# A change to a kernel

A Trainium2 kernel in raw Bass. Each change is traced through the code before it is run; then its result is given, and at the end why.

## The inputs

From the reference program:

~~~python
kernel_name = 'mk_cond_seq_d2_seqx_r8_97dd11'
~~~

The reference program's inputs, by name, type and shape:

~~~text
x: float32 [16, 128, 144]
cond_1152: float32 [16, 144]
L0_cond_W_qkv: float32 [144, 432]
L0_cond_b_qkv: float32 [432]
L0_cond_W_proj: float32 [144, 144]
L0_cond_b_proj: float32 [144]
L0_cond_W_fc1: float32 [144, 576]
L0_cond_b_fc1: float32 [576]
L0_cond_W_fc2: float32 [576, 144]
L0_cond_b_fc2: float32 [144]
L0_cond_W_ada: float32 [144, 864]
L0_cond_b_ada: float32 [864]
L1_cond_P: float32 [144, 64]
L1_cond_W: float32 [2016, 144]
L1_cond_b: float32 [2016]
~~~

## The kernel

This version passes the check below. Parts that the changes do not touch are left out, as marked.

~~~python
from contextlib import ExitStack
from math import factorial
import concourse.bass as bass
from concourse import mybir
ALU = mybir.AluOpType
ACT = mybir.ActivationFunctionType
AX = mybir.AxisListType
F32 = mybir.dt.float32
BF16 = mybir.dt.bfloat16
I32 = mybir.dt.int32
class Links:
    def __init__(self, eng, sem, apart=None):
        self.eng, self.sem, self.base, self.n, self.apart = eng, sem, 0, 0, apart
    def link(self, ins):
        self.n += 1
        ins.then_inc(self.sem, 1)
        wait(self.eng, self.sem, self.base + self.n, self.apart)
    def mark(self, ins):
        self.n += 1
        ins.then_inc(self.sem, 1)
        return self.n
    def need(self, mark):
        wait(self.eng, self.sem, self.base + mark, self.apart)
    def paired(self, body, per, first, loop_first, loop_last, last):
        for b in range(first, loop_first):
            body(b, b % 2)
        with self.eng.Fori(loop_first // 2, (loop_last + 1) // 2) as i:
            outer_n, outer_base = self.n, self.base
            self.base, self.n = (i - loop_first // 2) * (2 * per) + (outer_base + outer_n), 0
            for parity in range(2):
                body(2 * i + parity, parity)
            assert self.n == 2 * per, self.n
            self.base, self.n = outer_base, outer_n
        self.n += per * (loop_last - loop_first + 1)
        for b in range(loop_last + 1, last + 1):
            body(b, b % 2)
def wait(eng, sem, value, apart=None):
    if isinstance(value, int) and value <= 0:
        return
    eng.wait_ge(sem, value)
    if apart is not None and not isinstance(value, int):
        eng.sem_inc(apart, 1)
def adaln_block_then_rotation(nc, x, cond, W_qkv, b_qkv, W_proj, b_proj, W_fc1, b_fc1, W_fc2, b_fc2,
                              W_ada, b_ada, P, W, bvec, gates_dram, out):
    B, L, C = x.shape
    H = 16
    D = C // H
    FF = W_fc1.shape[1]
    RD = P.shape[1]
    NSK = W.shape[0]
    EPS = 1e-6
    SCALE = float(D) ** -0.5
    C1, C2 = 128, C - 128
    K2 = C2 + 1
    SL = 64
    NP6 = 6 * D
    NC = B // 2
    FK = FF // 128
    FR = FF - 128 * FK
    WP = 126
    WK = NSK // WP
    QB = RD // B
    N_ID, N_ALL, N_FILL = 8, 12, 20
    SQ = 4
    DEG = 12
    THETA = 1.58
    XSQ = 12
    assert B >= DEG + SQ and L == 128 and NSK == RD * (RD - 1) // 2 and WP * WK == NSK and B % 2 == 0
    with ExitStack() as ctx:
        def sb(name, shape, dt=F32):
            return ctx.enter_context(nc.sbuf_tensor(name, shape, dt))
        def sem(name):
            return ctx.enter_context(nc.semaphore(name))
        bank = [ctx.enter_context(nc.psum_tensor(f"bank{i}", [128, 512], F32)) for i in range(8)]
        x_all = sb("x_all", [128, B, C])
# ... lines 76 to 80 left out
        wproj = sb("wproj", [128, 4, C])
        wskew = sb("wskew", [WP, WK, C])
        wskT1, wskT2 = sb("wskT1", [C1, NSK]), sb("wskT2", [K2, NSK])
# ... lines 84 to 91 left out
        headsel = sb("headsel", [128, 2, 8, 128], BF16)
        zeros = sb("zeros", [128, 128])
        hs = sb("hs", [128, 2, 8])
# ... lines 95 to 103 left out
        sT1, sT2 = sb("sT1", [C1, B]), sb("sT2", [K2, B])
# ... lines 105 to 107 left out
        stats = sb("stats", [128, B, 6])
        mv = sb("mv", [128, B, 2])
# ... lines 110 to 116 left out
        QT = [[sb(f"QT{p}{n}", [128, H // 4, 128], BF16) for n in range(2)] for p in range(2)]
        KT = [[sb(f"KT{p}{n}", [128, 2, H // 4, 128], BF16) for n in range(2)] for p in range(2)]
        v144 = sb("v144", [128, C])
        V = [sb(f"V{p}", [128, H, 32]) for p in range(2)]
        nmax = sb("nmax", [128, 2, 8])
        nmr = sb("nmr", [128, 2, 8])
        NM = sb("NM", [128, 2, SL], BF16)
        NMT = sb("NMT", [128, 128], BF16)
        E = sb("E", [128, 4, 4, 128])
        Osb = sb("Osb", [128, 512])
        rsum = sb("rsum", [128, 128])
        ON = sb("ON", [128, 4, 128])
# ... lines 129 to 134 left out
        UT = sb("UT", [128, C])
        U1, U2 = sb("U1", [C1, RD]), sb("U2", [C2, RD])
        ET = sb("ET", [RD, 2, RD])
        PT = sb("PT", [RD, C])
        Z = sb("Z", [128, 3 * RD])
# ... lines 140 to 151 left out
        rowsq = sb("rowsq", [128, NC])
        fro = sb("fro", [128, NC])
        over = sb("over", [128, NC, XSQ])
        nsc = sb("nsc", [128, NC])
        mstep = sb("mstep", [128, NC])
        flag = sb("flag", [1, 2], I32)
        s_ldc, s_lda, s_ldw, s_ldx, s_ldq, s_ldp, s_ldm, s_ldP = (
            sem(n) for n in ("s_ldc", "s_lda", "s_ldw", "s_ldx", "s_ldq", "s_ldp", "s_ldm", "s_ldP"))
        s_gst, s_gld, s_out = sem("s_gst"), sem("s_gld"), sem("s_out")
        o_dve, o_act, o_pool = sem("o_dve"), sem("o_act"), sem("o_pool")
        s_apart = [sem(f"s_apart{i}") for i in range(4)]
        k_id, k_zero, k_all, k_pad, k_fill, k_more = (sem(n) for n in ("k_id", "k_zero", "k_all", "k_pad", "k_fill", "k_more"))
        s_sil, s_sTp, s_sT, s_adaP, s_mod, s_gsb, s_wTp, s_wTd1, s_wTd2, s_vP, s_v = (
            sem(n) for n in ("s_sil", "s_sTp", "s_sT", "s_adaP", "s_mod", "s_gsb", "s_wTp", "s_wTd1", "s_wTd2", "s_vP", "s_v"))
        s_LP, s_L, s_LTp, s_B, s_rsq, s_frp, s_anyp, s_flag = (
            sem(n) for n in ("s_LP", "s_L", "s_LTp", "s_B", "s_rsq", "s_frp", "s_anyp", "s_flag"))
        s_Bs, s_ck, s_typ, s_Y, s_X, s_Xp, s_xsp, s_xs, s_xd, s_R = (
            sem(n) for n in ("s_Bs", "s_ck", "s_typ", "s_Y", "s_X", "s_Xp", "s_xsp", "s_xs", "s_xd", "s_R"))
        s_Gp, s_Z, s_var1, s_rstd1, s_var2, s_rstd2 = (
            sem(n) for n in ("s_Gp", "s_Z", "s_var1", "s_rstd1", "s_var2", "s_rstd2"))
# ... lines 172 to 183 left out
        def slot(h):
            g, p = h // 2, h % 2
            return g, p, 2 * (g // 4) + p, g % 4
        def head(q, i):
            return 2 * (4 * (q // 2) + i) + q % 2
        def within(b, first, last):
            return not isinstance(b, int) or first <= b <= last
        def normalizing(b):
            return within(b, -2, B - 3)
        def prepares(b):
            return within(b, -1, B - 2)
        def scoring(b):
            return within(b, 0, B - 1)
        def weighing(b):
            return within(b, 1, B)
        def closing(b):
            return within(b, 2, B + 1)
        ATTENTION = (-2, 2, DEG - 1, B + 1)
        MLP = (-2, 4, B - 3, B + 2)
        def only(b, step):
            return isinstance(b, int) and b == step
        def term(b):
            return within(b, 2, DEG)
        def squaring(b):
            return isinstance(b, int) and DEG + 2 <= b < DEG + 2 + SQ
        def parts_of(stack, first, n, step):
            slots = stack[:, :, 0:NP6].rearrange("p h (s d) -> p h s d", d=D)
            return slots[:, :, first:first + (n - 1) * step + 1:step, :]
        PLACES = (((0, 3, 1), (3, 2, 2), (4, 1, 1)), ((2, 3, 1), (0, 2, 5), (1, 1, 1)))
        def heads_of(t, which):
            return t[:, which, :].rearrange("p (h a d) -> p h a d", h=H, a=1)
        block = ctx.enter_context(nc.Block())
        @block.sync
        def _(sp):
            sp.dma_start(cond_sb[:, :], cond).then_inc(s_ldc, 16)
            wv = W.rearrange("(k p) c -> p k c", p=WP)
            for n in range(4):
                sp.dma_start(wskew[:, 4 * n:4 * n + 4, :], wv[:, 4 * n:4 * n + 4, :]).then_inc(s_ldw, 16)
            sp.dma_start(wskT2[C2:K2, :], bvec.rearrange("(a n) -> a n", a=1)).then_inc(s_ldw, 16)
            xv = x.rearrange("b t c -> t b c")
            for n in range(4):
                sp.dma_start(x_all[:, 4 * n:4 * n + 4, :], xv[:, 4 * n:4 * n + 4, :]).then_inc(s_ldx, 16)
            sp.dma_start(wfc1a[:, :], W_fc1[0:C1, :]).then_inc(s_ldm, 16)
            sp.wait_ge(k_pad, 2)
            sp.dma_start(wfc1b[0:C2, :], W_fc1[C1:C, :]).then_inc(s_ldm, 16)
            sp.dma_start(wfc1b[C2:K2, :], b_fc1.rearrange("(a n) -> a n", a=1)).then_inc(s_ldm, 16)
            sp.dma_start(wfc2a[:, :, :], W_fc2[0:128 * FK, :].rearrange("(k p) n -> p k n", p=128)).then_inc(s_ldm, 16)
            sp.dma_start(wfc2b[0:FR, :], W_fc2[128 * FK:FF, :]).then_inc(s_ldm, 16)
            sp.dma_start(wfc2b[FR:FR + 1, :], b_fc2.rearrange("(a n) -> a n", a=1)).then_inc(s_ldm, 16)
            sp.wait_ge(s_gsb, 1)
            sp.dma_start(gates_dram, gates_sb[:, :]).then_inc(s_gst, 16)
            sp.wait_ge(s_gst, 16)
            gd = gates_dram.rearrange("(a b) n -> a (b n)", a=1)
            sp.dma_start(gates[:, :, :].rearrange("p b n -> p (b n)"),
                         gd.to_broadcast([128, B * 2 * C])).then_inc(s_gld, 16)
            def store(b):
                wait(sp, m_out, b + 1)
                sp.dma_start(out[bass.ds(b, 1), :, :].rearrange("a t c -> t (a c)"),
                             x_all[:, bass.ds(b, 1), :].rearrange("p a c -> p (a c)")).then_inc(s_out, 16)
            store(0)
            with sp.Fori(1, B) as b:
                store(b)
            sp.wait_ge(s_out, 16 * B)
        @block.gpsimd
        def _(pool):
            lk = Links(pool, o_pool, s_apart[0])
            link = lk.link
            made = {}
            def make(ins, done):
                made[done] = made.get(done, 0) + 1
                ins.then_inc(done, 1)
                pool.wait_ge(done, made[done])
            def diagonal(t, own=slice(0, 128)):
                size = t.shape[1]
                make(nc.gpsimd.affine_select(out=t, in_=zeros[own, 0:size], compare_op=ALU.not_equal, fill=1.0,
                                             base=0, pattern=[[-1, size]], channel_multiplier=1), k_id)
            def below_diagonal(t, own, fill):
                make(nc.gpsimd.affine_select(out=t, in_=zeros[own, 0:RD], compare_op=ALU.is_ge, fill=fill,
                                             base=0, pattern=[[1, RD]], channel_multiplier=-1), k_id)
# ... lines 263 to 269 left out
            for own in (lo, hi):
                below_diagonal(negmask[own, :], own, -1.0)
            for own in (lo, hi):
                below_diagonal(lower[own, :], own, 1.0)
            make(nc.gpsimd.tensor_copy(identb[:, :], ident[:, :]), k_id)
            assert made[k_id] == N_ID
            pool.wait_ge(k_fill, 1)
            wp = W_proj.rearrange("(a i b d) n -> i a b d n", a=2, i=4, b=2)
            for i in range(4):
                for q in range(4):
                    pool.dma_start(wproj[32 * i:32 * i + D, q, :], wp[i, q // 2, q % 2, :, :]).then_inc(s_ldp, 16)
            pool.dma_start(wproj[D:D + 1, 0, :], b_proj.rearrange("(a n) -> a n", a=1)).then_inc(s_ldp, 16)
            pool.wait_ge(k_fill, N_FILL)
            for p in range(2):
                for n in range(3):
                    make(nc.gpsimd.affine_select(out=hs[:, p, :], in_=hs[:, p, :], compare_op=ALU.not_equal, fill=1.0,
                                                 base=-64 * p - n, pattern=[[-3, 8]], channel_multiplier=1), k_all)
            rows = sumrow[:, :, :].rearrange("p q (i r) -> p q i r", i=4)
            make(nc.gpsimd.affine_select(out=rows, in_=rows, compare_op=ALU.not_equal, fill=1.0, base=0,
                                         pattern=[[-1, 4], [-32, 4], [0, 32]], channel_multiplier=1), k_all)
            make(nc.gpsimd.tensor_copy(headsel[:, :, :, :].rearrange("p a g t -> p (a g) t"),
                                       hs[:, :, :].rearrange("p a (g t) -> p (a g) t", t=1).to_broadcast([128, 16, 128])),
                 k_all)
            for p in range(2):
                for n in range(2):
                    make(nc.gpsimd.memset(KT[p][n][:, :, :, :], 0.0), k_all)
            assert made[k_all] == N_ALL
            def inverse_roots(seen, n, done):
                wait(pool, seen, n, s_apart[0])
                var = mv[:, :, 1:2].rearrange("p b a -> p (b a)")
                link(nc.gpsimd.tensor_scalar(rstd[:, :], var, EPS, None, ALU.add))
                nc.gpsimd.tensor_tensor(rstd[:, :], rstd[:, :], mhalf[:, :], ALU.pow).then_inc(done, 1)
            inverse_roots(s_var1, 1, s_rstd1)
            def rest(b, which, stack):
                wait(pool, s_hi, 2 * b + 1 + which, s_apart[0])
                wait(pool, s_lo, 2 * b, s_apart[0])
                nc.gpsimd.tensor_tensor(heads_of(res, which), heads_of(qk32, which),
                                        parts_of(stack, PLACES[which][0][0], 1, 1), ALU.subtract).then_inc(s_rest, 1)
            def low(b, which, stack):
                wait(pool, s_mid, 2 * b + 1 + which, s_apart[0])
                nc.gpsimd.tensor_tensor(parts_of(stack, *PLACES[which][2]), heads_of(res, which),
                                        parts_of(stack, PLACES[which][1][0], 1, 1), ALU.subtract).then_inc(s_lo, 1)
            def selector(k, n):
                wait(pool, s_Brow, k - 3, s_apart[0])
                nc.gpsimd.tensor_copy(sel[:, n, :], ident[:, bass.ds(k, 1)].to_broadcast([128, 128])).then_inc(s_sel, 1)
            def square_root(k):
                wait(pool, s_Gstep, k + 1, s_apart[0])
                at = bass.ds(k, 1)
                link(nc.gpsimd.tensor_tensor(root[:, at], rec[:, at], mhalf[:, 0:1], ALU.pow))
                nc.gpsimd.tensor_tensor(nroot2[:, at], root[:, at], mtwo[:, :], ALU.mult).then_inc(s_root, 1)
            def masked_column(k):
                wait(pool, s_Bstep, k, s_apart[0])
                nc.gpsimd.tensor_tensor(zm[:, :], Z[:, bass.ds(k + 2 * RD, 1)], negmask[:, bass.ds(k, 1)],
                                        ALU.mult).then_inc(s_zm, 1)
            def coefficient(b):
                nc.gpsimd.tensor_tensor(ckI[:, :], ident[:, :], coef[:, bass.ds(b - 2, 1)].to_broadcast([128, 128]),
                                        ALU.mult).then_inc(s_ck, 1)
            def spread_values(b, parity):
                wait(pool, s_v144, b + 1, s_apart[0])
                wait(pool, s_pv, 4 * b - 4, s_apart[0])
                nc.gpsimd.tensor_copy(V[parity][:, :, 0:D], v144[:, :].rearrange("p (h d) -> p h d", h=H)).then_inc(s_V, 1)
            def added(b):
                wait(pool, s_pr, b + 2, s_apart[0])
                xb = x_all[:, bass.ds(b, 1), :].rearrange("p a c -> p (a c)")
                nc.gpsimd.tensor_tensor(xb, xb, tmp[:, :], ALU.add).then_inc(s_x1, 1)
# ... lines 335 to 355 left out
            lk.paired(attention, QB, *ATTENTION)
            pool.wait_ge(s_Bstep, RD)
            nc.gpsimd.tensor_tensor(dG[:, :], Z[:, 0:RD], eye2[:, :], ALU.mult).then_inc(s_diag, 1)
            nc.gpsimd.tensor_tensor(dB[:, :], Z[:, 2 * RD:3 * RD], eye2[:, :], ALU.mult).then_inc(s_diag, 1)
            pool.wait_ge(s_dred, 2)
            link(nc.gpsimd.tensor_tensor(usc[:, 2:3], usc[:, 0:1], mhalf[:, 0:1], ALU.pow))
            link(nc.gpsimd.tensor_scalar(usc[:, 3:4], usc[:, 1:2], 0.0, -2.0, ALU.is_ge, ALU.mult))
            nc.gpsimd.tensor_scalar(usc[:, 0:1], usc[:, 3:4], 1.0, usc[:, 2:3], ALU.add, ALU.mult).then_inc(s_usc, 1)
            inverse_roots(s_var2, 1, s_rstd2)
        @block.scalar
        def _(act):
            lk = Links(act, o_act)
            link = lk.link
            act.dma_start(wada1[:, :], W_ada[0:C1, :]).then_inc(s_lda, 16)
            act.dma_start(wada2[0:C2, :], W_ada[C1:C, :]).then_inc(s_lda, 16)
            act.dma_start(wada2[C2:K2, :], b_ada.rearrange("(a n) -> a n", a=1)).then_inc(s_lda, 16)
            for p in range(2):
                act.dma_start(p1[:, p, :], P[0:C1, :]).then_inc(s_ldP, 16)
                act.dma_start(p2[:, p, :], P[C1:C, :]).then_inc(s_ldP, 16)
            act.dma_start(wqkv1[:, :], W_qkv[0:C1, :]).then_inc(s_ldq, 16)
            act.wait_ge(k_pad, 1)
            act.dma_start(wqkv2[0:C2, :], W_qkv[C1:C, :]).then_inc(s_ldq, 16)
            act.dma_start(wqkv2[C2:K2, :], b_qkv.rearrange("(a n) -> a n", a=1)).then_inc(s_ldq, 16)
            act.wait_ge(s_ldc, 16)
            nc.scalar.activation(sexp[:, :], cond_sb[:, :], ACT.Exp, scale=-1.0).then_inc(s_sil, 1)
            for n in range(4):
                wait(act, s_wTp, n + 1)
                nc.scalar.activation(wskT1[:, 504 * n:504 * n + 504], bank[2 * (n % 2)][:, 0:504], ACT.Copy).then_inc(s_wTd1, 1)
            for n in range(4):
                wait(act, s_vP, n + 1)
                nc.scalar.activation(v[:, 1 + 504 * n:505 + 504 * n], bank[n][0:B, 0:504], ACT.Copy).then_inc(s_v, 1)
            def evacuated(M, bk, seen, n, done):
                act.wait_ge(seen, n)
                nc.scalar.activation(M[:, :, :].rearrange("p c n -> p (c n)"), bank[bk][:, :], ACT.Copy).then_inc(done, 1)
            def modulated(b, tp, done, free, freed, row, src):
                wait(act, tp, b + 1)
                wait(act, free, freed)
                for t, m, n in ((hT1[:, :], mod1, C1), (hT2[0:C2, :], mod2, C2)):
                    nc.scalar.activation(t, src[0:n, (0 if n == C1 else 128):(128 if n == C1 else 256)], ACT.Identity,
                                         bias=m[:, row, bass.ds(b, 1)], scale=m[:, row + 1, bass.ds(b, 1)]).then_inc(done, 1)
            def attention(b, parity):
                if weighing(b):
                    act.wait_ge(s_nmT, b)
                    wait(act, s_ST, 4 * b - 4)
                    nc.scalar.activation(NMT[:, :], bank[0][:, 256:320].bitcast(BF16), ACT.Copy).then_inc(s_NMT, 1)
                if prepares(b):
                    wait(act, s_qkv, b + 2)
                    wait(act, s_rest, 2 * b + 2)
                    nc.scalar.activation(qk32[:, 0, :], bank[1][:, 0:C], ACT.Copy, scale=SCALE).then_inc(s_qk32, 1)
                    nc.scalar.activation(qk32[:, 1, :], bank[1][:, C:2 * C], ACT.Copy).then_inc(s_qk32, 1)
                if scoring(b):
                    stacks_transposed(b, parity, 1)
                if prepares(b):
                    wait(act, s_QKp, 2 * b + 2)
                    wait(act, s_qk32, 2 * b + 4)
                    for which, stack in enumerate((qs, ks)):
                        place = PLACES[which][0]
                        nc.scalar.activation(parts_of(stack, *place), heads_of(qk32, which).to_broadcast([128, H, place[1], D]),
                                             ACT.Copy).then_inc(s_hi, 1)
                if closing(b):
                    act.wait_ge(s_pv, 4 * b - 4)
                    nc.scalar.activation(Osb[:, :], bank[5][:, :], ACT.Copy).then_inc(s_O, 1)
                if weighing(b):
                    exponentials(b - 1, 0)
                if prepares(b):
                    for which, stack in enumerate((qs, ks)):
                        place = PLACES[which][1]
                        wait(act, s_rest, 2 * b + 3 + which)
                        nc.scalar.activation(parts_of(stack, *place), heads_of(res, which).to_broadcast([128, H, place[1], D]),
                                             ACT.Copy).then_inc(s_mid, 1)
                if weighing(b):
                    exponentials(b - 1, 1)
                if squaring(b):
                    evacuated(Xm, 0, s_Xp, b - DEG - 1, s_X)
                    evacuated(Ym, 2, s_Xp, b - DEG - 1, s_Y)
                if prepares(b):
                    wait(act, s_V, b + 1)
                    nc.scalar.activation(v144[:, :], bank[1][:, 2 * C:3 * C], ACT.Copy).then_inc(s_v144, 1)
                    stacks_transposed(b + 1, 1 - parity, 0)
                if term(b):
# ... lines 436 to 444 left out
            def exponentials(b, q):
                act.wait_ge(s_ST, 4 * b + q + 1)
                wait(act, s_sums, b)
                nc.scalar.activation(E[:, q, :, :].rearrange("p i t -> p (i t)"), bank[4][:, :],
                                     ACT.Exp).then_inc(s_E, 1)
            def stacks_transposed(b, parity, n):
                wait(act, s_QKp, 2 * b + n + 1)
                wait(act, s_ST, 4 * b - 6 + 2 * n)
                nc.scalar.activation(QT[parity][n][:, :, :].rearrange("p g t -> p (g t)"),
                                     bank[2][:, 0:256].bitcast(BF16), ACT.Copy).then_inc(s_QKT, 1)
                for p in range(2):
                    own = slice(64 * p, 64 * p + 64)
                    nc.scalar.activation(KT[parity][n][own, p, :, :].rearrange("p g t -> p (g t)"),
                                         bank[2][own, 256:512].bitcast(BF16), ACT.Copy).then_inc(s_QKT, 1)
            act.wait_ge(s_mod, 4)
            act.wait_ge(k_all, N_ALL)
            act.wait_ge(k_fill, N_FILL)
            lk.paired(attention, 0, *ATTENTION)
            def gelu(b, parity):
                wait(act, m_fc1, b + 1)
                wait(act, m_fc2, b - 1)
                nc.scalar.activation(gT[parity][:, 0:FK, :].rearrange("p k t -> p (k t)"), bank[1][:, :],
                                     ACT.Gelu_apprx_tanh).then_inc(m_gT, 1)
                nc.scalar.activation(gT[parity][0:FR, FK, :], bank[2][0:FR, 0:128], ACT.Gelu_apprx_tanh).then_inc(m_gT, 1)
            def mlp(b, parity):
                if within(b, 0, B - 1):
                    gelu(b, parity)
                if within(b, -1, B - 2):
                    modulated(b + 1, m_xnT, m_hT, m_fc1, b + 1, 2, bank[0])
            lk.paired(mlp, 0, *MLP)
        @block.vector
        def _(dve):
            lk = Links(dve, o_dve)
            link = lk.link
            TT, TS, STT = nc.vector.tensor_tensor, nc.vector.tensor_scalar, nc.vector.scalar_tensor_tensor
            def flat(t):
                return t[:, :, :].rearrange("p c n -> p (c n)")
            def fill(t, value):
                nc.vector.memset(t, value).then_inc(k_fill, 1)
# ... lines 484 to 502 left out
            for k in range(DEG - 1):
                lk.mark(nc.vector.memset(coef[:, k:k + 1], 1.0 / factorial(DEG - 2 - k)))
            dve.wait_ge(k_fill, N_FILL)
            for p in range(2):
                lk.mark(nc.vector.memset(V[p][:, :, D:D + 1], 1.0))
# ... lines 508 to 511 left out
            link(ins)
            dve.wait_ge(k_id, N_ID)
            dve.wait_ge(s_Gp, 1)
            nc.vector.tensor_copy(Z[:, 0:RD], bank[7][:, 0:RD]).then_inc(s_Z, 1)
# ... lines 516 to 522 left out
            dve.wait_ge(s_sTp, 1)
            dve.wait_ge(k_id, N_ID)
            nc.vector.tensor_copy(sT1[:, :], bank[6][0:C1, 0:B]).then_inc(s_sT, 1)
            nc.vector.tensor_copy(sT2[0:C2, :], bank[6][0:C2, B:2 * B]).then_inc(s_sT, 1)
            for n in range(4):
                wait(dve, s_wTp, n + 1)
                nc.vector.tensor_copy(wskT2[0:C2, 504 * n:504 * n + 504],
                                      bank[1 + 2 * (n % 2)][0:C2, 0:504]).then_inc(s_wTd2, 1)
            dve.wait_ge(s_adaP, 1)
            for m, n, o in ((mod1, C1, 0), (mod2, C2, 64)):
                ps = bank[6][0:n, o:o + 4 * B].rearrange("p (k a b) -> p k a b", k=2, a=2)
                mm = m[:, :, :].rearrange("p (k a) b -> p k a b", k=2)
                nc.vector.tensor_copy(mm[:, :, 0, :], ps[:, :, 0, :]).then_inc(s_mod, 1)
                TS(mm[:, :, 1, :], ps[:, :, 1, :], 1.0, None, ALU.add).then_inc(s_mod, 1)
            nc.vector.tensor_copy(gates_sb[:, :], bank[6][0:B, 128:128 + 2 * C]).then_inc(s_gsb, 1)
            dve.wait_ge(s_ldx, 64)
            for b in range(B):
                ins = nc.vector.bn_stats(stats[:, b, :], x_all[:, b, :])
            link(ins)
            for b in range(B):
                ins = nc.vector.bn_aggr(mv[:, b, :], stats[:, b, :])
            ins.then_inc(s_var1, 1)
            link(nc.vector.tensor_copy(eye8[:, :, :], eye2[:, :].rearrange("p (a n) -> p a n", a=1).to_broadcast([128, 8, RD])))
            dve.sem_inc(k_more, 1)
            def triangles():
                dve.wait_ge(s_LP, 1)
                TT(A0[:, :, 0:RD - 1].rearrange("p c i -> p i c"),
                   bank[4][:, 0:(RD - 1) * NC].rearrange("p (i c) -> p i c", c=NC),
                   lower[:, 0:RD - 1].rearrange("p (i a) -> p i a", a=1).to_broadcast([128, RD - 1, NC]),
                   ALU.mult).then_inc(s_L, 1)
            def generator():
                dve.wait_ge(s_LTp, 1)
                link(TT(flat(Bm), flat(A0), bank[6][:, :], ALU.subtract))
                link(TT(flat(A0), flat(Bm), flat(Bm), ALU.mult))
                nc.vector.tensor_reduce(rowsq[:, :], A0[:, :, :], AX.X, ALU.add).then_inc(s_rsq, 1)
# ... lines 558 to 571 left out
            def any_over():
                dve.wait_ge(s_anyp, 1)
                link(nc.vector.tensor_reduce(nsc[0:32, 0:1], bank[6][0:32, NC:2 * NC], AX.X, ALU.add))
                nc.vector.tensor_copy(flag[0:1, 0:1], nsc[0:1, 0:1]).then_inc(s_flag, 1)
                dve.wait_ge(s_flag, 1)
                dve.sem_inc(s_pr, 1)
# ... lines 578 to 600 left out
            def normalized(b, free, done):
                wait(dve, free, b)
                TS(xn[:, :], x_all[:, bass.ds(b, 1), :].rearrange("p a c -> p (a c)"),
                   mv[:, bass.ds(b, 1), 0:1].rearrange("p a c -> p (a c)"), rstd[:, bass.ds(b, 1)],
                   ALU.subtract, ALU.mult).then_inc(done, 1)
# ... lines 606 to 635 left out
            def gated(b):
                dve.wait_ge(s_proj, b + 1)
                TT(tmp[:, :], bank[6][:, 0:C],
                   gates[:, bass.ds(b, 1), 0:C].rearrange("p a c -> p (a c)"), ALU.mult).then_inc(s_pr, 1)
            def statistics(b):
                dve.wait_ge(s_x1, b + 1)
                nc.vector.bn_stats(stats[:, bass.ds(b, 1), :].rearrange("p a c -> p (a c)"),
                                   x_all[:, bass.ds(b, 1), :].rearrange("p a c -> p (a c)")).then_inc(s_st1, 1)
            def reciprocal_sums(b):
                dve.wait_ge(s_sums, b + 1)
                nc.vector.reciprocal(rsum[:, :], bank[6][:, 0:128]).then_inc(s_rsum, 1)
            def divided(b):
                dve.wait_ge(s_O, b + 1)
                dve.wait_ge(s_div, b + 1)
                TT(ON[:, :, :].rearrange("p q t -> p (q t)"), Osb[:, :], bank[6][:, :], ALU.mult).then_inc(s_on, 1)
# ... lines 651 to 679 left out
            def maxima_parts(b):
                dve.wait_ge(s_max, 4 * b + 4)
                wait(dve, s_nmT, b)
                parts = NM[:, :, 0:24].rearrange("p s (g r) -> p s g r", r=3)
                link(nc.vector.tensor_copy(parts[:, :, :, 0], nmax[:, :, :]))
                link(TT(nmr[:, :, :], nmax[:, :, :], parts[:, :, :, 0], ALU.subtract))
                link(nc.vector.tensor_copy(parts[:, :, :, 1], nmr[:, :, :]))
                TT(parts[:, :, :, 2], nmr[:, :, :], parts[:, :, :, 1], ALU.subtract).then_inc(s_nm, 1)
# ... lines 688 to 741 left out
        def _(pe):
            mm = nc.tensor.matmul
            pe.wait_ge(s_ldP, 64)
            pe.wait_ge(k_id, N_ID)
            pe.wait_ge(k_fill, N_FILL)
            def twice(t):
                return t.rearrange("p a n -> p (a n)")
# ... lines 749 to 756 left out
            for n in range(4):
                pe.wait_ge(s_ldw, 80)
                wait(pe, s_wTd1, n - 1)
                wait(pe, s_wTd2, n - 1)
                for j in range(4):
                    pe.transpose(bank[2 * (n % 2)][:, WP * j:WP * j + WP], wskew[:, 4 * n + j, 0:C1], ident[0:WP, 0:WP])
# ... lines 763 to 765 left out
            pe.wait_ge(s_sT, 2)
            pe.wait_ge(s_lda, 48)
            for kind, col in enumerate((0, 1, 3, 4)):
                for o, c0, n in ((0, 0, C1), (64, C1, C2)):
# ... lines 770 to 772 left out
                    mm(dst, wada2[:, cols], sT2[:, :], start=False, stop=True)
            for n, col in enumerate((2, 5)):
                dst = bank[6][0:B, 128 + C * n:128 + C * n + C]
                mm(dst, sT1[:, :], wada1[:, col * C:col * C + C], start=True, stop=False)
                ins = mm(dst, sT2[:, :], wada2[:, col * C:col * C + C], start=False, stop=True)
            ins.then_inc(s_adaP, 1)
            pe.wait_ge(s_wTd1, 4)
            pe.wait_ge(s_wTd2, 4)
            for n in range(4):
                mm(bank[n][0:B, 0:504], sT1[:, :], wskT1[:, 504 * n:504 * n + 504], start=True, stop=False)
                mm(bank[n][0:B, 0:504], sT2[:, :], wskT2[:, 504 * n:504 * n + 504], start=False, stop=True).then_inc(s_vP, 1)
            def both(c):
                for p in range(2):
                    yield slice(64 * p, 64 * p + 64), slice(RD * c, RD * c + RD)
            def product(bk, lhs, rhs):
                for c in range(NC):
                    for own, cols in both(c):
                        ins = mm(bank[bk][own, cols], lhs[own, c, :], rhs[own, c, :], start=True, stop=True)
                return ins
            def windows(first, last):
                for i in range(first, last):
                    at = (RD - 1) * i - i * (i - 1) // 2 - i
                    for p in range(2):
                        ins = mm(bank[4][64 * p:64 * p + RD, NC * i:NC * i + NC], v[:, at:at + RD],
                                 ident[0:B, p:B:2], start=True, stop=True)
                if last == RD - 1:
                    ins.then_inc(s_LP, 1)
            def matrices_T(M, bk, done):
                for c in range(NC):
                    for own, cols in both(c):
                        ins = mm(bank[bk][own, cols], M[own, c, :], eye2[own, :], start=True, stop=True)
                ins.then_inc(done, 1)
            def horner(b):
                pe.wait_ge(s_ck, b - 1)
                pe.wait_ge(s_Y, b - 1)
                wait(pe, s_NMT, b)
                mm(bank[0][:, :], ckI[:, :], eye8[:, :, :].rearrange("p c n -> p (c n)"), start=True, stop=False)
                for c in range(NC):
                    for own, cols in both(c):
                        ins = mm(bank[0][own, cols], Bm[own, c, :], Ym[own, c, :], start=False, stop=(c == NC - 1))
                ins.then_inc(s_typ, 1)
            def squared(b):
                pe.wait_ge(s_X, b - DEG - 1)
                pe.wait_ge(s_Y, b - 2)
                wait(pe, s_NMT, min(b, B))
                wait(pe, s_QKT, min(6 * b + 6, 6 * B))
                product(0, Ym, Xm)
                product(2, Xm, Ym).then_inc(s_Xp, 1)
            def transposed(b, src_ready, done, free, freed):
                wait(pe, src_ready, b + 1)
                wait(pe, free, freed)
                pe.transpose(bank[0][:, 0:128], xn[:, 0:C1], ident[:, :])
                pe.transpose(bank[0][0:C2, 128:256], xn[:, C1:C], ident[:, :]).then_inc(done, 1)
            def qkv(b):
                pe.wait_ge(s_hT, 2 * b + 2)
                wait(pe, s_qk32, 2 * b)
                wait(pe, s_v144, b)
                mm(bank[1][:, 0:3 * C], hT1[:, :], wqkv1[:, :], start=True, stop=False)
                mm(bank[1][:, 0:3 * C], hT2[:, :], wqkv2[:, :], start=False, stop=True).then_inc(s_qkv, 1)
            def stacks_T(b, n):
                wait(pe, s_lo, 2 * b + 2)
                wait(pe, s_QKT, 6 * b + 3 * n)
                for which, stack in enumerate((qs, ks)):
                    for g in range(4):
                        h = 2 * (4 * n + g)
                        at = 256 * which + 64 * g
                        ins = pe.transpose(bank[2][:, at:at + 64].bitcast(BF16),
                                           stack[:, h:h + 2, :].rearrange("p h s -> p (h s)"), identb[:, :])
                ins.then_inc(s_QKp, 1)
            def scores(q, b, parity):
                wait(pe, s_QKT, 6 * b + (2, 3, 5, 6)[q])
                wait(pe, s_max, 4 * b + q)
                for i in range(4):
                    ins = mm(bank[3][:, 128 * i:128 * i + 128], QT[parity][q // 2][:, i, :],
                             KT[parity][q // 2][:, q % 2, i, :], start=True, stop=True)
                ins.then_inc(s_S, 1)
            def scores_T(q, b, parity):
                wait(pe, s_NMT, b + 1)
                wait(pe, s_E, 4 * b + q)
                for i in range(4):
                    dst = bank[4][:, 128 * i:128 * i + 128]
                    mm(dst, KT[parity][q // 2][:, q % 2, i, :], QT[parity][q // 2][:, i, :], start=True, stop=False)
                    ins = mm(dst, headsel[:, q % 2, 4 * (q // 2) + i, :], NMT[:, :], start=False, stop=True)
                ins.then_inc(s_ST, 1)
            def values(q, b, parity):
                wait(pe, s_E, 4 * b + q + 1)
                if q == 0:
                    wait(pe, s_O, b)
                    pe.wait_ge(s_V, b + 1)
                for i in range(4):
                    own, cols = slice(32 * i, 32 * i + 32), slice(128 * q, 128 * q + 128)
                    ins = mm(bank[5][own, cols], V[parity][:, head(q, i), :], E[:, q, i, :], start=True, stop=True)
                ins.then_inc(s_pv, 1)
            def sums(b):
                wait(pe, s_pr, b + 1)
                for q in range(4):
                    for i in range(4):
                        own = slice(32 * i, 32 * i + 32)
                        ins = mm(bank[6][own, 0:128], sumsel[:, q, :], E[:, q, i, :],
                                 start=(q == 0), stop=(q == 3))
                ins.then_inc(s_sums, 1)
            def division(b):
                pe.wait_ge(s_rsum, b + 1)
                for q in range(4):
                    ins = mm(bank[6][:, 128 * q:128 * q + 128], sumrow[:, q, :], rsum[:, :], start=True, stop=True)
                ins.then_inc(s_div, 1)
            def G_row(k, n):
                pe.wait_ge(s_sel, k + 1)
                wait(pe, s_Gstep, k)
                wait(pe, s_Bstep, k - 1)
                mm(bank[7][:, 0:2 * RD], sel[:, n, :], Z[:, 0:2 * RD], start=True, stop=True).then_inc(s_Grow, 1)
            def B_row(k, n):
                wait(pe, s_Bstep, k)
                mm(bank[7][:, 2 * RD:3 * RD], sel[:, n, :], Z[:, 2 * RD:3 * RD], start=True, stop=True).then_inc(s_Brow, 1)
            def projection(b):
                pe.wait_ge(s_on, b + 1)
                for q in range(4):
                    ins = mm(bank[6][:, 0:C], ON[:, q, :], wproj[:, q, :], start=(q == 0), stop=(q == 3))
                ins.then_inc(s_proj, 1)
            def attention(b, parity):
                for q in range(4):
# ... lines 894 to 931 left out
                    if q == 1 and closing(b):
                        division(b - 2)
                    if weighing(b):
                        scores_T(q, b - 1, 1 - parity)
                    if q == 2 and closing(b):
                        projection(b - 2)
                    if only(b, 0):
                        windows(16 * q, min(16 * q + 16, RD - 1))
                    if q == 1 and term(b):
                        horner(b)
                    if q == 1 and only(b, DEG + 1):
                        pe.wait_ge(s_Y, DEG)
                        pe.wait_ge(s_NMT, b)
                        matrices_T(Ym, 0, s_typ)
# ... lines 946 to 950 left out
                    if q == 3 and only(b, 1):
                        pe.wait_ge(s_Bs, 1)
                        mm(bank[6][0:32, NC:2 * NC], ones[:, :], over[:, :, 0], start=True, stop=True).then_inc(s_anyp, 1)
            pe.wait_ge(s_ldq, 48)
            pe.wait_ge(k_all, N_ALL)
            pe.wait_ge(k_more, 1)
            pe.wait_ge(s_v, 4)
            pe.wait_ge(s_Z, 4)
            pe.wait_ge(s_ldp, 16 * 17)
            paired(pe, attention, *ATTENTION)
            pe.wait_ge(s_flag, 1)
            pe.wait_ge(s_X, 1 + SQ)
            pe.wait_ge(s_Y, DEG + SQ)
# ... lines 964 to 992 left out
            def fc1(b):
                wait(pe, m_hT, 2 * b + 2)
                wait(pe, m_gT, 2 * b)
                for k in range(FK + 1):
                    n = 128 if k < FK else FR
                    dst = bank[1][:, 128 * k:128 * k + 128] if k < FK else bank[2][0:FR, 0:128]
                    mm(dst, wfc1a[:, 128 * k:128 * k + n], hT1[:, :], start=True, stop=False)
                    ins = mm(dst, wfc1b[:, 128 * k:128 * k + n], hT2[:, :], start=False, stop=True)
                ins.then_inc(m_fc1, 1)
            def fc2(b, parity):
                wait(pe, m_gT, 2 * b + 2)
                wait(pe, m_x2, b)
                for k in range(FK):
                    mm(bank[3][:, 0:C], gT[parity][:, k, :], wfc2a[:, k, :], start=(k == 0), stop=False)
                mm(bank[3][:, 0:C], gT[parity][0:FR + 1, FK, :], wfc2b[:, :], start=False, stop=True).then_inc(m_fc2, 1)
            def x2_T(b, parity):
                wait(pe, m_x2, b + 1)
                wait(pe, m_xT, 2 * b)
                pe.transpose(bank[4][:, 0:128], x2[parity][:, 0:C1], ident[:, :])
                pe.transpose(bank[4][0:C2, 128:256], x2[parity][:, C1:C], ident[:, :]).then_inc(m_x2T, 1)
            def projected(b):
                wait(pe, m_xT, 2 * b + 2)
                wait(pe, m_zT, b)
                mm(bank[5][0:RD, 0:128], U1[:, :], xT1[:, :], start=True, stop=False)
                mm(bank[5][0:RD, 0:128], U2[:, :], xT2[:, :], start=False, stop=True).then_inc(m_z, 1)
            def rotated(b):
                wait(pe, m_zT, b + 1)
                wait(pe, m_out, b)
                mm(bank[6][:, 0:C], zT[:, :], M_all[:, bass.ds(b, 1), :].rearrange("p a c -> p (a c)"),
                   start=True, stop=True).then_inc(m_rot, 1)
# ... lines 1023 to 1039 left out
def paired(eng, body, *steps):
    Links(eng, None).paired(body, 0, *steps)
_INS = ["x", "cond_1152", "L0_cond_W_qkv", "L0_cond_b_qkv", "L0_cond_W_proj", "L0_cond_b_proj", "L0_cond_W_fc1",
        "L0_cond_b_fc1", "L0_cond_W_fc2", "L0_cond_b_fc2", "L0_cond_W_ada", "L0_cond_b_ada", "L1_cond_P", "L1_cond_W",
        "L1_cond_b"]
def kernel(**inputs):
# ... lines 1046 to 1051 left out
    for name in _INS:
        a = _np.ascontiguousarray(inputs[name])
        arrays[f"in_{name}_dram"] = a
        args.append(nc.dram_tensor(f"in_{name}_dram", a.shape, _mybir.dt.from_np(a.dtype), kind="ExternalInput").ap())
    B, L, C = inputs["x"].shape
    args.append(nc.dram_tensor("gates_dram", (B, 2 * C), _mybir.dt.float32, kind="Internal").ap())
    args.append(nc.dram_tensor("out_dram", (B, L, C), _mybir.dt.float32, kind="ExternalOutput").ap())
# ... lines 1059 to 1062 left out
~~~

## The check

Each version is built for the chip and then run in the instruction-level simulator with its race detector on. The run must end, and the outputs must be finite and agree with the reference within bounds. A version can fail by a data race, a semaphore race, a deadlock, NaN or inf, wrong values, a read of memory that it has not written, or a refusal by the build. The simulator fills memory that was never written with NaN and refuses most reads of bytes that still belong to an earlier tile.

## Change 1, to the kernel above

~~~diff
--- before.py
+++ after.py
@@ -60,7 +60,7 @@
     WP = 126
     WK = NSK // WP
     QB = RD // B
-    N_ID, N_ALL, N_FILL = 8, 12, 20
+    N_ID, N_ALL, N_FILL = 8, 11, 20
     SQ = 4
     DEG = 12
     THETA = 1.58
@@ -160,7 +160,7 @@
         s_gst, s_gld, s_out = sem("s_gst"), sem("s_gld"), sem("s_out")
         o_dve, o_act, o_pool = sem("o_dve"), sem("o_act"), sem("o_pool")
         s_apart = [sem(f"s_apart{i}") for i in range(4)]
-        k_id, k_zero, k_all, k_pad, k_fill, k_more = (sem(n) for n in ("k_id", "k_zero", "k_all", "k_pad", "k_fill", "k_more"))
+        k_id, k_zero, k_all, k_pad, k_fill, k_more, k_head = (sem(n) for n in ("k_id", "k_zero", "k_all", "k_pad", "k_fill", "k_more", "k_head"))
         s_sil, s_sTp, s_sT, s_adaP, s_mod, s_gsb, s_wTp, s_wTd1, s_wTd2, s_vP, s_v = (
             sem(n) for n in ("s_sil", "s_sTp", "s_sT", "s_adaP", "s_mod", "s_gsb", "s_wTp", "s_wTd1", "s_wTd2", "s_vP", "s_v"))
         s_LP, s_L, s_LTp, s_B, s_rsq, s_frp, s_anyp, s_flag = (
@@ -230,6 +230,12 @@
             sp.dma_start(wfc2a[:, :, :], W_fc2[0:128 * FK, :].rearrange("(k p) n -> p k n", p=128)).then_inc(s_ldm, 16)
             sp.dma_start(wfc2b[0:FR, :], W_fc2[128 * FK:FF, :]).then_inc(s_ldm, 16)
             sp.dma_start(wfc2b[FR:FR + 1, :], b_fc2.rearrange("(a n) -> a n", a=1)).then_inc(s_ldm, 16)
+            sp.wait_ge(k_fill, 1)
+            wp = W_proj.rearrange("(a i b d) n -> i a b d n", a=2, i=4, b=2)
+            for i in range(4):
+                for q in range(4):
+                    sp.dma_start(wproj[32 * i:32 * i + D, q, :], wp[i, q // 2, q % 2, :, :]).then_inc(s_ldp, 16)
+            sp.dma_start(wproj[D:D + 1, 0, :], b_proj.rearrange("(a n) -> a n", a=1)).then_inc(s_ldp, 16)
             sp.wait_ge(s_gsb, 1)
             sp.dma_start(gates_dram, gates_sb[:, :]).then_inc(s_gst, 16)
             sp.wait_ge(s_gst, 16)
@@ -273,12 +279,6 @@
                 below_diagonal(lower[own, :], own, 1.0)
             make(nc.gpsimd.tensor_copy(identb[:, :], ident[:, :]), k_id)
             assert made[k_id] == N_ID
-            pool.wait_ge(k_fill, 1)
-            wp = W_proj.rearrange("(a i b d) n -> i a b d n", a=2, i=4, b=2)
-            for i in range(4):
-                for q in range(4):
-                    pool.dma_start(wproj[32 * i:32 * i + D, q, :], wp[i, q // 2, q % 2, :, :]).then_inc(s_ldp, 16)
-            pool.dma_start(wproj[D:D + 1, 0, :], b_proj.rearrange("(a n) -> a n", a=1)).then_inc(s_ldp, 16)
             pool.wait_ge(k_fill, N_FILL)
             for p in range(2):
                 for n in range(3):
@@ -287,9 +287,6 @@
             rows = sumrow[:, :, :].rearrange("p q (i r) -> p q i r", i=4)
             make(nc.gpsimd.affine_select(out=rows, in_=rows, compare_op=ALU.not_equal, fill=1.0, base=0,
                                          pattern=[[-1, 4], [-32, 4], [0, 32]], channel_multiplier=1), k_all)
-            make(nc.gpsimd.tensor_copy(headsel[:, :, :, :].rearrange("p a g t -> p (a g) t"),
-                                       hs[:, :, :].rearrange("p a (g t) -> p (a g) t", t=1).to_broadcast([128, 16, 128])),
-                 k_all)
             for p in range(2):
                 for n in range(2):
                     make(nc.gpsimd.memset(KT[p][n][:, :, :, :], 0.0), k_all)
@@ -378,15 +375,20 @@
             act.dma_start(wqkv2[C2:K2, :], b_qkv.rearrange("(a n) -> a n", a=1)).then_inc(s_ldq, 16)
             act.wait_ge(s_ldc, 16)
             nc.scalar.activation(sexp[:, :], cond_sb[:, :], ACT.Exp, scale=-1.0).then_inc(s_sil, 1)
+            act.wait_ge(k_all, 6)
+            nc.scalar.activation(headsel[:, :, :, :].rearrange("p a g t -> p (a g) t"),
+                                 hs[:, :, :].rearrange("p a (g t) -> p (a g) t", t=1).to_broadcast([128, 16, 128]),
+                                 ACT.Copy).then_inc(k_head, 1)
             for n in range(4):
                 wait(act, s_wTp, n + 1)
                 nc.scalar.activation(wskT1[:, 504 * n:504 * n + 504], bank[2 * (n % 2)][:, 0:504], ACT.Copy).then_inc(s_wTd1, 1)
-            for n in range(4):
-                wait(act, s_vP, n + 1)
-                nc.scalar.activation(v[:, 1 + 504 * n:505 + 504 * n], bank[n][0:B, 0:504], ACT.Copy).then_inc(s_v, 1)
             def evacuated(M, bk, seen, n, done):
                 act.wait_ge(seen, n)
                 nc.scalar.activation(M[:, :, :].rearrange("p c n -> p (c n)"), bank[bk][:, :], ACT.Copy).then_inc(done, 1)
+            def generator_entries(first, last):
+                for n in range(first, last):
+                    wait(act, s_vP, n + 1)
+                    nc.scalar.activation(v[:, 1 + 504 * n:505 + 504 * n], bank[4 + n % 2][0:B, 0:504], ACT.Copy).then_inc(s_v, 1)
             def modulated(b, tp, done, free, freed, row, src):
                 wait(act, tp, b + 1)
                 wait(act, free, freed)
@@ -412,6 +414,8 @@
                         place = PLACES[which][0]
                         nc.scalar.activation(parts_of(stack, *place), heads_of(qk32, which).to_broadcast([128, H, place[1], D]),
                                              ACT.Copy).then_inc(s_hi, 1)
+                if only(b, -1):
+                    generator_entries(0, 2)
                 if closing(b):
                     act.wait_ge(s_pv, 4 * b - 4)
                     nc.scalar.activation(Osb[:, :], bank[5][:, :], ACT.Copy).then_inc(s_O, 1)
@@ -423,6 +427,8 @@
                         wait(act, s_rest, 2 * b + 3 + which)
                         nc.scalar.activation(parts_of(stack, *place), heads_of(res, which).to_broadcast([128, H, place[1], D]),
                                              ACT.Copy).then_inc(s_mid, 1)
+                if only(b, -1):
+                    generator_entries(2, 4)
                 if weighing(b):
                     exponentials(b - 1, 1)
                 if squaring(b):
@@ -528,6 +534,13 @@
                 wait(dve, s_wTp, n + 1)
                 nc.vector.tensor_copy(wskT2[0:C2, 504 * n:504 * n + 504],
                                       bank[1 + 2 * (n % 2)][0:C2, 0:504]).then_inc(s_wTd2, 1)
+                dve.wait_ge(s_ldx, 16 * (n + 1))
+                for b in range(4 * n, 4 * n + 4):
+                    ins = nc.vector.bn_stats(stats[:, b, :], x_all[:, b, :])
+            link(ins)
+            for b in range(B):
+                ins = nc.vector.bn_aggr(mv[:, b, :], stats[:, b, :])
+            ins.then_inc(s_var1, 1)
             dve.wait_ge(s_adaP, 1)
             for m, n, o in ((mod1, C1, 0), (mod2, C2, 64)):
                 ps = bank[6][0:n, o:o + 4 * B].rearrange("p (k a b) -> p k a b", k=2, a=2)
@@ -535,13 +548,6 @@
                 nc.vector.tensor_copy(mm[:, :, 0, :], ps[:, :, 0, :]).then_inc(s_mod, 1)
                 TS(mm[:, :, 1, :], ps[:, :, 1, :], 1.0, None, ALU.add).then_inc(s_mod, 1)
             nc.vector.tensor_copy(gates_sb[:, :], bank[6][0:B, 128:128 + 2 * C]).then_inc(s_gsb, 1)
-            dve.wait_ge(s_ldx, 64)
-            for b in range(B):
-                ins = nc.vector.bn_stats(stats[:, b, :], x_all[:, b, :])
-            link(ins)
-            for b in range(B):
-                ins = nc.vector.bn_aggr(mv[:, b, :], stats[:, b, :])
-            ins.then_inc(s_var1, 1)
             link(nc.vector.tensor_copy(eye8[:, :, :], eye2[:, :].rearrange("p (a n) -> p a n", a=1).to_broadcast([128, 8, RD])))
             dve.sem_inc(k_more, 1)
             def triangles():
@@ -776,11 +782,14 @@
                 mm(dst, sT1[:, :], wada1[:, col * C:col * C + C], start=True, stop=False)
                 ins = mm(dst, sT2[:, :], wada2[:, col * C:col * C + C], start=False, stop=True)
             ins.then_inc(s_adaP, 1)
-            pe.wait_ge(s_wTd1, 4)
-            pe.wait_ge(s_wTd2, 4)
-            for n in range(4):
-                mm(bank[n][0:B, 0:504], sT1[:, :], wskT1[:, 504 * n:504 * n + 504], start=True, stop=False)
-                mm(bank[n][0:B, 0:504], sT2[:, :], wskT2[:, 504 * n:504 * n + 504], start=False, stop=True).then_inc(s_vP, 1)
+            def generator_entries(first, last):
+                pe.wait_ge(s_wTd1, 4)
+                pe.wait_ge(s_wTd2, 4)
+                for n in range(first, last):
+                    wait(pe, s_v, n - 1)
+                    dst = bank[4 + n % 2][0:B, 0:504]
+                    mm(dst, sT1[:, :], wskT1[:, 504 * n:504 * n + 504], start=True, stop=False)
+                    mm(dst, sT2[:, :], wskT2[:, 504 * n:504 * n + 504], start=False, stop=True).then_inc(s_vP, 1)
             def both(c):
                 for p in range(2):
                     yield slice(64 * p, 64 * p + 64), slice(RD * c, RD * c + RD)
@@ -935,7 +944,10 @@
                         scores_T(q, b - 1, 1 - parity)
                     if q == 2 and closing(b):
                         projection(b - 2)
+                    if only(b, -1) and q < 2:
+                        generator_entries(2 * q, 2 * q + 2)
                     if only(b, 0):
+                        pe.wait_ge(s_v, 4)
                         windows(16 * q, min(16 * q + 16, RD - 1))
                     if q == 1 and term(b):
                         horner(b)
@@ -954,7 +966,7 @@
             pe.wait_ge(s_ldq, 48)
             pe.wait_ge(k_all, N_ALL)
             pe.wait_ge(k_more, 1)
-            pe.wait_ge(s_v, 4)
+            pe.wait_ge(k_head, 1)
             pe.wait_ge(s_Z, 4)
             pe.wait_ge(s_ldp, 16 * 17)
             paired(pe, attention, *ATTENTION)
~~~

### Trace

1. Hunks, in the diff's order.
- `N_ALL` goes from 12 to 11, and semaphore `k_head` is added.
- SP queue: the `k_fill` wait and the 17 `wproj` DMAs (`s_ldp`) go in ahead of the `s_gsb` wait; the same block leaves Pool.
- Pool: the `headsel` copy (one `k_all`) goes.
- ScalarE: `act.wait_ge(k_all, 6)` and the `headsel` activation (`k_head`) come before the `wskT1` evacuations. The four `v` evacuations become `generator_entries`, reading banks 4 and 5, at b = -1.
- VectorE: `bn_stats` moves into the `wskT2` loop, behind `dve.wait_ge(s_ldx, 16 * (n + 1))`; `bn_aggr` and `s_var1` move up, and the old `s_ldx` 64 block goes.
- TensorE: the v matmuls move to b = -1, banks 4 and 5, with their `s_wTd1`/`s_wTd2` waits; `s_v` 4 moves to b = 0; `k_head` 1 replaces it before the loop.

2. Does the `k_all` count still add up? The `hs` selects give 2*3 = 6, `rows` makes 7, and the four `KT` memsets make 11. `assert made[k_all] == N_ALL` holds. At `k_all` 6 all six `hs` selects are complete, because `make` waits after each instruction. The activation then reads finished `hs`. `headsel` is BF16 in SBUF, a legal ScalarE output, and the values are 0 or 1. PE waits `k_head` 1 before the loop that holds `scores_T`. This closes.

3. Can ScalarE's wait on `k_all` 6 hang? Pool reaches it after `k_id` work and `k_fill` 20, which VectorE produces in its opening fills. The printed Pool lines up to that point have no wait on ScalarE's `s_wTd1`. No cycle shows.

4. Are the `wproj` DMAs sound on SP? They are plain fp32 copies, which HWDGE does. `sp.wait_ge(k_fill, 1)` is the same gate that Pool had for the zero fill, and the 17 increments of 16 end at the one wait `s_ldp, 16 * 17`, the full total. Closed. The first wait on SP before them, `k_pad` 2, was there already.

5. Next, the moved statistics. The producers are
`for n in range(4): sp.dma_start(x_all[:, 4 * n:4 * n + 4, :], ...).then_inc(s_ldx, 16)`.
SP issues the four with no wait in between, so all four are in flight on one semaphore, which ends at 64. The old consumer waited 64, the total. The new one waits 16 at n = 0, then reads `x_all[:, 0:4, :]`; 32 at n = 1 for images 4 to 7; 48 at n = 2 for 8 to 11; 64 at n = 3.

6. Does `s_ldx` >= 16 mean that the first DMA landed? The Trainium skill's page on DMA says that the 16 increments come from engines that finish independently, and that with two DMAs in flight on one semaphore a wait for 16*(k+1) can pass before DMA k has landed, since the next DMA's early completions fill the count. Concretely, 12 engine increments from chunk 0 and 4 from chunk 1 make 16 while parts of chunk 0 are missing. The same page denies FIFO completion for an issuing engine. So at n = 0, 1 and 2 the value waited for can be reached by different sets of increments.

7. Could anything earlier on VectorE force the landing? In iteration 0 the wait before is `wait(dve, s_wTp, 1)`, from PE transposes that need `s_ldw` 80. Those five DMAs were issued by SP before x's, and their completion says nothing of `s_ldx`. The other printed waits, `s_sTp` and `k_id`, concern the conditioning path and the masks. Nothing printed waits for `s_ldx` 64 before iteration 0. The suspicion stands: the waits at 16, 32 and 48 are ambiguous on this program whatever the timing, and only the one at 64 is sound. The other load waits printed, `s_ldc` 16, `s_ldw` 80, `s_lda` 48, `s_ldq` 48, `s_ldp` 16 * 17, `s_ldP` 64, are totals.

8. `stats` and `bn_aggr`: `link(ins)` stands after the loop on the last `bn_stats`, and `bn_aggr` follows its wait. The last `bn_aggr` increments `s_var1`, as before. The number of links is unchanged, so the `o_dve` values still match.

9. Generator matmuls on PE at b = -1: q = 0 runs n = 0, 1 (banks 4, 5; `s_v` waits -1 and 0 are skipped). q = 1 runs n = 2 after `s_v` 1 and n = 3 after `s_v` 2, each bank freed by its reader. ScalarE reads 0 and 1 after `s_hi`, 2 and 3 after `s_mid`. `v` is complete at `s_v` 4, which `windows` waits for before writing bank 4. `scores_T` and `values` do not use banks 4 and 5 before b = 1. The left-out PE attention lines decide where `stacks_T` sits relative to q = 0; no claim is made on it.

10. What went with the removed PE block? `pe.wait_ge(s_wTd1, 4)` and `s_wTd2` 4 used to precede the loop, and `s_v` 4 too. Now they first run at b = -1. During the transposes, n = 2 waited `s_wTd1` 1 and n = 3 waited 2, so ScalarE's read of bank 0 at n = 2 (`s_wTd1` 3) is not ordered with PE by then. The first `transposed` writes `bank[0][:, 0:128]` and waits on its source, `xn` from VectorE. `k_head` does not help: its activation is issued before the `wskT1` evacuations.

11. Does another chain reach ScalarE's third evacuation? `normalized` follows VectorE's `wskT2` copies, which cover banks 1 and 3, plus `s_rstd1` from Pool, fed by `s_var1`. None of these printed lines waits on ScalarE after the `headsel` activation. The call of `transposed` for image 0 is left out, so its `free` argument is unseen; with a freed count of 0 the wait would be skipped. Bank 0 is thus a likely second fault, a write by PE against a read by ScalarE. Bank 2 is safer, since `stacks_T` needs `s_lo`, which follows ScalarE work issued after all the evacuations.

12. Ranking. The partial `s_ldx` waits are fully printed and are reached during the setup, before any image is normalized; the bank 0 overlap comes later and rests partly on unseen call arguments. Neither involves a wrong operand or a count that cannot be reached. The forecast is a semaphore race on `s_ldx`, at VectorE's wait for 16, with a PSUM data race on bank 0 as the next candidate.

Verdict before the run: it fails with a semaphore race (chance of passing: 4 in 100).

### Result

The version failed with a semaphore race.

~~~text
SemaphoreRace: DVE (I-1564) waits for semaphore $103 s_ldx >= 16, which can be met by SP (I-58) (incremented it to 16) and also by SP (I-61) (incremented it to 64): on hardware the wait may pass after either.
~~~

## Trying a fix

Steps 5 to 7 already found it: DVE (I-1564) is the wait for 16 on `s_ldx`, while SP (I-58) and SP (I-61) belong to the four unordered x loads, ending at 64. Only that total is sound. Steps 10 and 11's likely bank 0 overlap is mended too, by hoisting the `s_wTd1` and `s_wTd2` waits.

~~~diff
--- before.py
+++ after.py
@@ -535,5 +535,5 @@
                 nc.vector.tensor_copy(wskT2[0:C2, 504 * n:504 * n + 504],
                                       bank[1 + 2 * (n % 2)][0:C2, 0:504]).then_inc(s_wTd2, 1)
-                dve.wait_ge(s_ldx, 16 * (n + 1))
+                dve.wait_ge(s_ldx, 64)
                 for b in range(4 * n, 4 * n + 4):
                     ins = nc.vector.bn_stats(stats[:, b, :], x_all[:, b, :])
@@ -783,7 +783,7 @@
                 ins = mm(dst, sT2[:, :], wada2[:, col * C:col * C + C], start=False, stop=True)
             ins.then_inc(s_adaP, 1)
+            pe.wait_ge(s_wTd1, 4)
+            pe.wait_ge(s_wTd2, 4)
             def generator_entries(first, last):
-                pe.wait_ge(s_wTd1, 4)
-                pe.wait_ge(s_wTd2, 4)
                 for n in range(first, last):
                     wait(pe, s_v, n - 1)
~~~

The count 64 needs every x load, and SP issues those without waiting for VectorE's copies, so the wait is unambiguous and reachable. PE's hoisted waits put all skew evacuations before the attention loop writes bank 0, and ScalarE reaches them without later PE work. The `o_dve` and `s_vP` counts stay. The main risk is the left-out order in PE's attention at b = -1, where `stacks_T` or `qkv` could conflict with `generator_entries`. Chance of passing: 84 in 100.

The patched version passed the check.

The run confirms the patched version in the simulator; it was not run on a chip. Waiting for 64 cures the `s_ldx` fault but adds more order than needed: statistics of images 0 to 3 also wait for the other three loads, so their overlap with those loads is given up. Four semaphores would keep it. The hoisted `s_wTd1` and `s_wTd2` waits were not tested alone. The forecast's risk rested on left-out lines; no fault showed there.

## Why change 1 failed

The Trainium skill's DMA page gives the rule: with two DMAs in flight on one semaphore, early engine completions of a later one can fill the count, and it asks for one semaphore per in-flight slot. Before the change VectorE waited for the total, which takes all four loads. A chip is exposed too: the page reports stale reads on trn2 from this pattern, so `bn_stats` could read data that has not landed. This kernel on a chip: not run.

The trace in hindsight. The forecast was right, and steps 5 to 7 decided it. Recounted: 6 + 1 + 4 = 11 for `k_all`, 17 `wproj` loads, and b = -1 waits of -1, 0, 1 and 2 on `s_v` all hold. Step 10 slips in one place: of the waits it lists, `s_v` 4 first runs at b = 0, as step 1 says, and only the `s_wTd1` and `s_wTd2` waits run at b = -1. Step 7's list of VectorE's other printed waits leaves out `k_fill`, `s_Gp` and the waits on `o_dve` inside `link`; none is a wait on `s_ldx`, so its conclusion stands. Steps 9 to 11 leaned on left-out PE lines; steps 9 and 11 said so. The first result settles the `s_ldx` doubt only; it does not report the bank 0 overlap of steps 10 and 11. The patched version does not have that overlap: `s_wTd1` 4 and `s_wTd2` 4 now stand before PE's attention loop. Whether it would have failed alone: not run.

To carry over. When one wait for the total of several DMAs in flight on one semaphore is split into waits for partial counts, check whether another of those DMAs can supply the count; if so, give each group that is waited for its own semaphore, issue the later DMAs only after the earlier ones have completed, or keep the wait at the total.
